# Layernormed graph convolution with degree normalisation, ReLU and a residual

A Trainium2 kernel in raw Bass, and a series of changes to it. Each change is traced through the code, then its result is given.

The kernel normalises `x`, applies ReLU and multiplies by the transposed weight to fill `support`, then walks `adj` in 512 × 512 blocks: 16 column steps `k`, each with 16 visits in groups of four. For a visit SP loads a block into `col[c]`, PE transposes it into `tp`, ACT and DVE split it into `hi` and `lo`, and PE multiplies it by the degree-scaled `s_hi` and `s_lo`, after which DVE adds the product into `acc`. Row degrees are gathered in `part`: ACT sums blocks on and above the diagonal from `row`, DVE sums blocks below it from `col`, and GpSimd raises the totals to the power -0.5. A last loop transposes `acc` back, adds the identity term, scales, applies ReLU and adds `x`. Ordering between engines is by explicit semaphores, whose main-loop counts are mostly built from the visit number `v = k * NB + g * VU + c`.

## The reference

~~~python
import numpy as np
import jax
import jax.numpy as jnp
def _softmax(x, axis=-1):
    return jax.nn.softmax(x, axis=axis)
def _gelu(x):
    return jax.nn.gelu(x, approximate=True)
def _silu(x):
    return jax.nn.silu(x)
def _sigmoid(x):
    return jax.nn.sigmoid(x)
def _layernorm(x, axis=-1, eps=1e-05):
    m = jnp.mean(x, axis=axis, keepdims=True)
    v = jnp.var(x, axis=axis, keepdims=True)
    return (x - m) / jnp.sqrt(v + eps)
def _scatter_add(tgt, idx, src, axis=0):
    return tgt.at[idx].add(src)
def _segment_sum(src, seg, n):
    return jax.ops.segment_sum(src, seg, n)
kernel_name = 'mk_adj_preln_d1_adj_r2_d2340b'
def setup_inputs(seed: int=0):
    np.random.seed(seed)
    _w = jnp.asarray
    def _rec_inputs():
        import jax
        import jax.numpy as jnp
        _gk = jax.random.key(seed)
        x = -0.0005207 + 1.001 * jax.random.normal(jax.random.fold_in(_gk, 1), (8192, 128), jnp.float32)
        _a = jax.random.bernoulli(jax.random.fold_in(_gk, 2), 0.000244141, (8192, 8192))
        _a = jnp.logical_or(_a, jnp.swapaxes(_a, -1, -2))
        _a = jnp.logical_or(_a, jnp.eye(8192, dtype=bool))
        _af = _a.astype(jnp.float32)
        _af = _af * jax.random.uniform(jax.random.fold_in(_gk, 3), (8192, 8192), jnp.float32, 0.05, 1)
        adj = _af
        return (x, adj)
    x, adj = _rec_inputs()
    def _L0_gnn_setup():
        import jax, jax.numpy as jnp
        import numpy as np
        N = 4096
        D_IN = 128
        D_OUT = 128
        key = jax.random.key(seed)
        k1, k2, k3 = jax.random.split(key, 3)
        x = jax.random.normal(k1, (N, D_IN), dtype=jnp.float32)
        adj = jax.random.uniform(k2, (N, N), dtype=jnp.float32)
        W = jax.random.normal(k3, (D_OUT, D_IN), dtype=jnp.float32) * (1.0 / np.sqrt(D_IN))
        return {'x': x, 'adj': adj, 'W': W}
    _L0_gnn_all = _L0_gnn_setup()
    _L0_gnn_in = {k: v for k, v in _L0_gnn_all.items() if k in ('W',)}
    del _L0_gnn_all
    return {'x': x, 'adj': adj, 'L0_gnn_W': _L0_gnn_in['W']}
def reference(x, adj, L0_gnn_W):
    import jax
    import jax.numpy as jnp
    def _L0_gnn_ref(x, adj, W):
        import jax, jax.numpy as jnp
        import numpy as np
        N = 4096
        D_IN = 128
        D_OUT = 128
        A_hat = adj + jnp.eye(adj.shape[0], dtype=adj.dtype)
        d_inv_sqrt = jnp.sum(A_hat, axis=1) ** (-0.5)
        A_norm = d_inv_sqrt[:, None] * A_hat * d_inv_sqrt[None, :]
        support = x @ W.T
        out = A_norm @ support
        return jax.nn.relu(out)
    h = jnp.maximum(_layernorm(x, axis=-1), 0.0)
    x = x + _L0_gnn_ref(h, adj, L0_gnn_W)
    return x
_drawn_inputs = setup_inputs
def setup_inputs(seed=0):
    import zlib
    import numpy as np
    out = dict(_drawn_inputs(seed))
    spreads = {}
    factors = {}
    for name, (base, spread) in spreads.items():
        noise = np.random.default_rng([zlib.crc32(name.encode()), seed]).standard_normal(out[name].shape)
        drawn = base * np.exp(spread * noise) if base else spread * noise
        out[name] = jnp.asarray(drawn.astype(out[name].dtype))
    for name, factor in factors.items():
        out[name] = (out[name] * factor).astype(out[name].dtype)
    return out
~~~

## The kernel

This version passes the check below.

~~~python
import concourse.bass as bass
from concourse import mybir
from contextlib import ExitStack
F32 = mybir.dt.float32
F32R = mybir.dt.float32r
ALU = mybir.AluOpType
ACT = mybir.ActivationFunctionType
AX = mybir.AxisListType
def gnn_kernel(nc: bass.Bass, x: bass.AP, adj: bass.AP, w: bass.AP, out: bass.AP):
    P = 128
    N, D = x.shape
    G = 512
    NB = N // G
    R = G // P
    NT = N // P
    VU = 4
    GROUPS = NB // VU
    XC = 4
    TX = NT // XC
    EPS = 1e-5
    CHAIN_X = TX + 5
    CHAIN_D = 1 + R
    adj_v = adj.rearrange("(i r p) j -> i p r j", r=R, p=P)
    x_v = x.rearrange("(t p) f -> p t f", p=P)
    out_v = out.rearrange("(t p) f -> p t f", p=P)
    ctx = ExitStack()
    with ctx:
        def sb(name, shape, dt=F32):
            return ctx.enter_context(nc.sbuf_tensor(name, shape, dt))
        def pb(name, shape):
            return ctx.enter_context(nc.psum_tensor(name, shape, F32))
        def sem(name):
            return ctx.enter_context(nc.semaphore(name))
        ident = sb("ident", [P, P])
        w_sb = sb("w_sb", [D, D])
        wT = sb("wT", [D, D])
        support = sb("support", [P, NT, D])
        acc = sb("acc", [D, N])
        col = [sb(f"col{i}", [P, R, G]) for i in range(VU)]
        row = [sb(f"row{i}", [P, R, G]) for i in range(2)]
        hi = [sb(f"hi{i}", [P, 2 * G], F32R) for i in range(4)]
        lo = [sb(f"lo{i}", [P, 2 * G], F32R) for i in range(4)]
        s_hi = [sb(f"s_hi{i}", [P, R, D], F32R) for i in range(2)]
        s_lo = [sb(f"s_lo{i}", [P, R, D], F32R) for i in range(2)]
        part = sb("part", [P, NT, NB])
        total = sb("total", [P, R])
        power = sb("power", [P, TX])
        root = sb("root", [P, R])
        dinv = sb("dinv", [P, NT])
        stats = sb("stats", [P, NT, 6])
        mean2 = sb("mean2", [P, NT])
        gap = sb("gap", [P, NT])
        var = sb("var", [P, NT])
        rstd = sb("rstd", [P, NT])
        shift = sb("shift", [P, NT])
        h = [sb(f"h{i}", [P, R, D]) for i in range(2)]
        hT = [sb(f"hT{i}", [D, R * P]) for i in range(2)]
        fin = [sb(f"fin{i}", [D, G]) for i in range(2)]
        y = [sb(f"y{i}", [P, R, D]) for i in range(2)]
        xin = [sb(f"xin{i}", [P, R, D]) for i in range(2)]
        o = [sb(f"o{i}", [P, R, D]) for i in range(2)]
        tp = [pb(f"tp{i}", [P, 2 * G]) for i in range(2)]
        prod = [pb(f"prod{i}", [P, G]) for i in range(2)]
        pre = [pb(f"pre{i}", [P, G]) for i in range(2)]
        ld_w, ident_ok, wT_ps, wT_ok = sem("ld_w"), sem("ident_ok"), sem("wT_ps"), sem("wT_ok")
        ld_x = [sem(f"ld_x{i}") for i in range(XC)]
        ld_col = [sem(f"ld_col{i}") for i in range(VU)]
        ld_row = [sem(f"ld_row{i}") for i in range(2)]
        stats_chain, stats_ok = sem("stats_chain"), sem("stats_ok")
        var_ok, rstd_ok, total_ok, root_ok = sem("var_ok"), sem("rstd_ok"), sem("total_ok"), sem("root_ok")
        h_ok, hT_ps, hT_ok, sup_ps, sup_ok = sem("h_ok"), sem("hT_ps"), sem("hT_ok"), sem("sup_ps"), sem("sup_ok")
        row_done = sem("row_done")
        tp_done, hi_done, lo_done = sem("tp_done"), sem("hi_done"), sem("lo_done")
        prod_done = sem("prod_done")
        bank_free = sem("bank_free")
        degree_chain, s_ready = sem("degree_chain"), sem("s_ready")
        fin_ok, back_done, t_ok, y_ok, o_ok = sem("fin_ok"), sem("back_done"), sem("t_ok"), sem("y_ok"), sem("o_ok")
        ld_xin = [sem(f"ld_xin{i}") for i in range(2)]
        st_out = [sem(f"st_out{i}") for i in range(2)]
        passed = {e: sem(f"passed_{e}") for e in ("sp", "act", "dve", "pool")}
        block = ctx.enter_context(nc.Block())
        def stand(eng, name):
            eng.sem_inc(passed[name], 1)
        def later(k, g, c, ahead):
            g, c = g + (c + ahead) // VU, (c + ahead) % VU
            return (k + 1, g - GROUPS, c) if isinstance(g, int) and g >= GROUPS else (k, g, c)
        def target(k, g, c):
            return (k + 1 + g * VU + c) & (NB - 1)
        def within(value, least, most):
            return value if isinstance(value, int) else value.with_bounds(min_val=least, max_val=most)
        def either(eng, a, b, then, otherwise):
            if isinstance(b, int) and (b <= 0 or isinstance(a, int)):
                if b > 0 and a < b:
                    then()
                elif otherwise is not None:
                    otherwise()
                return
            with eng.If(a < b):
                then()
            if otherwise is not None:
                with eng.Else():
                    otherwise()
        def groups(eng, body):
            with eng.Fori(0, NB // 2 - 1) as k2:
                for par in range(2):
                    k = k2 * 2 + par
                    with eng.Fori(0, GROUPS - 1) as g:
                        body(k, par, g, False, False)
                    body(k, par, GROUPS - 1, True, False)
            for par in range(2):
                k = NB - 2 + par
                with eng.Fori(0, GROUPS - 1) as g:
                    body(k, par, g, False, False)
                body(k, par, GROUPS - 1, True, par == 1)
        @block.sync
        def _(sp):
            def load_row(i, j, c):
                sp.dma_start(row[c][:], adj_v[bass.ds(i, 1), :, :, bass.ds(j * G, G)]
                             .rearrange("a p r c -> (a p) r c")).then_inc(ld_row[c], 16)
            def load_col(k, g, c):
                i = target(k, g, c)
                sp.dma_start(col[c][:], adj_v[bass.ds(i, 1), :, :, bass.ds(k * G, G)]
                             .rearrange("a p r c -> (a p) r c")).then_inc(ld_col[c], 16)
            sp.dma_start(w_sb[:], w).then_inc(ld_w, 16)
            for q in range(XC):
                sp.dma_start(support[:, q * TX:(q + 1) * TX, :], x_v[:, q * TX:(q + 1) * TX, :]).then_inc(ld_x[q], 16)
                if q < 2:
                    load_row(0, q, q)
            with sp.Fori(1, NB // 2) as m:
                for c in range(2):
                    sp.wait_ge(row_done, 2 * m + c - 1)
                    stand(sp, "sp")
                    load_row(0, 2 * m + c, c)
            for c in range(VU):
                load_col(0, 0, c)
            for c in range(2):
                sp.wait_ge(row_done, NB + c - 1)
                load_row(1, 1 + c, c)
            def body(k, par, g, step_end, end):
                for c in range(VU):
                    v = k * NB + g * VU + c
                    if not end:
                        sp.wait_ge(lo_done, 2 * v + 2)
                        stand(sp, "sp")
                        load_col(*later(k, g, c, VU))
                    if end and c >= 2:
                        continue
                    kr, gr, cr = later(k, g, c, 2)
                    s = gr * VU + cr
                    sp.wait_ge(row_done, v + NB + 1)
                    stand(sp, "sp")
                    either(sp, s, NB - 1 - kr,
                           lambda: load_row(within(kr + 1, 1, NB - 1), within(kr + 1 + s, 1, NB - 1), c % 2),
                           lambda: sp.sem_inc(ld_row[c % 2], 16))
            groups(sp, body)
            def load_xin(i, c):
                sp.dma_start(xin[c][:], x_v[:, bass.ds(i * R, R), :]).then_inc(ld_xin[c], 16)
            load_xin(0, 0)
            load_xin(1, 1)
            with sp.Fori(0, NB // 2 - 1) as m:
                for c in range(2):
                    i = 2 * m + c
                    sp.wait_ge(o_ok, i + 1)
                    stand(sp, "sp")
                    sp.dma_start(out_v[:, bass.ds(i * R, R), :], o[c][:]).then_inc(st_out[c], 16)
                    load_xin(i + 2, c)
            for c in range(2):
                i = NB - 2 + c
                sp.wait_ge(o_ok, i + 1)
                sp.dma_start(out_v[:, i * R:(i + 1) * R, :], o[c][:]).then_inc(st_out[c], 16)
            for c in range(2):
                sp.wait_ge(st_out[c], 16 * NB // 2)
        @block.gpsimd
        def _(pool):
            nc.gpsimd.memset(ident[:], 0.0).then_inc(ident_ok, 1)
            pool.wait_ge(ident_ok, 1)
            nc.gpsimd.affine_select(out=ident[:], in_=ident[:], compare_op=ALU.not_equal, fill=1.0, base=0,
                                    pattern=[[-1, P]], channel_multiplier=1).then_inc(ident_ok, 1)
            nc.gpsimd.memset(power[:], -0.5).then_inc(ident_ok, 1)
            pool.wait_ge(ident_ok, 3)
            for q in range(XC):
                pool.wait_ge(var_ok, q + 1)
                ts = slice(q * TX, (q + 1) * TX)
                nc.gpsimd.tensor_tensor(rstd[:, ts], var[:, ts], power[:], ALU.pow).then_inc(rstd_ok, 1)
            with pool.Fori(0, NB) as k:
                pool.wait_ge(total_ok, k + 1)
                stand(pool, "pool")
                nc.gpsimd.tensor_tensor(root[:], total[:], power[:, :R], ALU.pow).then_inc(root_ok, 1)
            pool.wait_ge(bank_free, 2 + NB * NB)
            for c in range(2):
                nc.gpsimd.tensor_copy(fin[c][:], acc[:, c * G:(c + 1) * G]).then_inc(fin_ok, 1)
            with pool.Fori(1, NB // 2) as m:
                for c in range(2):
                    pool.wait_ge(t_ok, 2 * m + c - 1)
                    nc.gpsimd.tensor_copy(fin[c][:], acc[:, bass.ds((2 * m + c) * G, G)]).then_inc(fin_ok, 1)
        @block.tensor
        def _(pe):
            pe.wait_ge(ident_ok, 2)
            pe.wait_ge(ld_w, 16)
            nc.tensor.transpose(prod[0][:, :D], w_sb[:], ident[:]).then_inc(wT_ps, 1)
            def h_transpose(b, c):
                pe.wait_ge(h_ok, R * (b + 1))
                for r in range(R):
                    ins = nc.tensor.transpose(pre[0][:, r * P:(r + 1) * P], h[c][:, r, :], ident[:])
                ins.then_inc(hT_ps, 1)
            def h_product(b, c):
                pe.wait_ge(hT_ok, b + 1)
                for r in range(R):
                    ins = nc.tensor.matmul(pre[1][:, r * D:(r + 1) * D], hT[c][:, r * P:(r + 1) * P], wT[:],
                                           start=True, stop=True)
                ins.then_inc(sup_ps, 1)
            pe.wait_ge(wT_ok, 1)
            h_transpose(0, 0)
            h_product(0, 0)
            h_transpose(1, 1)
            with pe.Fori(0, NB // 2 - 1) as m:
                for c in (1, 0):
                    b = 2 * m + 2 - c
                    pe.wait_ge(sup_ok, b)
                    h_product(b, c)
                    h_transpose(b + 1, 1 - c)
            pe.wait_ge(sup_ok, NB - 1)
            h_product(NB - 1, 1)
            def transposes(k, g, c, half):
                if half == 0:
                    pe.wait_ge(ld_col[c], 16 * (k * GROUPS + g + 1))
                for jj in range(2):
                    j = 2 * half + jj
                    for r in range(R):
                        ins = nc.tensor.transpose(tp[half][:, jj * G + r * P:jj * G + (r + 1) * P],
                                                  col[c][:, r, j * P:(j + 1) * P], ident[:])
                ins.then_inc(tp_done, 1)
            transposes(0, 0, 0, 0)
            transposes(0, 0, 0, 1)
            def body(k, par, g, step_end, end):
                for c in range(VU):
                    v = k * NB + g * VU + c
                    for half in range(2):
                        pe.wait_ge(lo_done, 2 * v + half + 1)
                        if not (end and c == VU - 1):
                            transposes(*later(k, g, c, 1), half)
                        if half == 0:
                            pe.wait_ge(bank_free, v + 1)
                            if c == 0:
                                pe.wait_ge(s_ready, k + 1)
                        a = (2 * c + half) % 4
                        for jj in range(2):
                            j = 2 * half + jj
                            at = slice(jj * G, (jj + 1) * G)
                            for n, (s, m) in enumerate(((s_hi, hi), (s_lo, hi), (s_hi, lo))):
                                ins = nc.tensor.matmul(prod[c % 2][:], s[par][:, j, :], m[a][:, at],
                                                       start=(j == 0 and n == 0), stop=(j == R - 1 and n == 2))
                    ins.then_inc(prod_done, 1)
            groups(pe, body)
            with pe.Fori(0, NB // 2) as m:
                for c in range(2):
                    pe.wait_ge(fin_ok, 2 * m + c + 1)
                    for r in range(R):
                        ins = nc.tensor.transpose(prod[c][:, r * D:(r + 1) * D], fin[c][:, r * P:(r + 1) * P], ident[:])
                    ins.then_inc(back_done, 1)
        @block.scalar
        def _(act):
            def row_sums(i, j, c):
                for r in range(R):
                    ins = nc.scalar.activation(row[c][:, r, :], row[c][:, r, :], ACT.Copy,
                                               accum_out=part[:, bass.ds(i * R + r, 1), bass.ds(j, 1)]
                                               .rearrange("p a b -> p (a b)"))
                return ins
            def layernorm(b, c):
                act.wait_ge(stats_ok, b // (TX // R) + 1)
                for r in range(R):
                    t = b * R + r
                    nc.scalar.activation(h[c][:, r, :], support[:, bass.ds(t, 1), :].rearrange("p a f -> p (a f)"),
                                         ACT.Relu, bias=shift[:, bass.ds(t, 1)],
                                         scale=rstd[:, bass.ds(t, 1)]).then_inc(h_ok, 1)
            layernorm(0, 0)
            layernorm(1, 1)
            with act.Fori(1, NB // 2) as m:
                for c in range(2):
                    act.wait_ge(hT_ps, 2 * m + c - 1)
                    layernorm(2 * m + c, c)
            act.wait_ge(hT_ok, NB)
            with act.Fori(0, NB // 2) as m:
                for c in range(2):
                    act.wait_ge(ld_row[c], 16 * (m + 1))
                    row_sums(0, 2 * m + c, c).then_inc(row_done, 1)
            def body(k, par, g, step_end, end):
                for c in range(VU):
                    s = g * VU + c
                    v = k * NB + s
                    act.wait_ge(bank_free, v + 1)
                    for half in range(2):
                        act.wait_ge(tp_done, 2 * v + half + 1)
                        nc.scalar.activation(hi[(2 * c + half) % 4][:], tp[half][:], ACT.Copy).then_inc(hi_done, 1)
                    act.wait_ge(ld_row[c % 2], 16 * (NB // 2 * (k + 1) + g * (VU // 2) + c // 2 + 1))
                    stand(act, "act")
                    either(act, s, NB - 1 - k,
                           lambda: row_sums(within(k + 1, 1, NB - 1), within(k + 1 + s, 1, NB - 1), c % 2)
                           .then_inc(row_done, 1),
                           lambda: nc.scalar.activation(row[c % 2][:, 0, 0:1], row[c % 2][:, 0, 0:1], ACT.Copy)
                           .then_inc(row_done, 1))
            groups(act, body)
            with act.Fori(0, NB // 2) as m:
                for c in range(2):
                    i = 2 * m + c
                    act.wait_ge(t_ok, i + 1)
                    for r in range(R):
                        ins = nc.scalar.activation(y[c][:, r, :], y[c][:, r, :], ACT.Relu,
                                                   scale=dinv[:, bass.ds(i * R + r, 1)])
                    ins.then_inc(y_ok, 1)
        @block.vector
        def _(dve):
            for n in range(2):
                nc.vector.memset(acc[:, n * (N // 2):(n + 1) * (N // 2)], 0.0).then_inc(bank_free, 1)
            dve.wait_ge(wT_ps, 1)
            nc.vector.tensor_copy(wT[:], prod[0][:, :D]).then_inc(wT_ok, 1)
            for q in range(XC):
                dve.wait_ge(ld_x[q], 16)
                done = q * CHAIN_X
                with dve.Fori(q * TX, (q + 1) * TX) as t:
                    nc.vector.bn_stats(stats[:, bass.ds(t, 1), :].rearrange("p a s -> p (a s)"),
                                       support[:, bass.ds(t, 1), :].rearrange("p a f -> p (a f)")).then_inc(stats_chain, 1)
                dve.wait_ge(stats_chain, done + TX)
                ts = slice(q * TX, (q + 1) * TX)
                even, odd = stats[:, ts, 0:3], stats[:, ts, 3:6]
                nc.vector.tensor_tensor(mean2[:, ts], even[:, :, 1], odd[:, :, 1], ALU.add).then_inc(stats_chain, 1)
                nc.vector.tensor_tensor(gap[:, ts], even[:, :, 1], odd[:, :, 1], ALU.subtract).then_inc(stats_chain, 1)
                nc.vector.tensor_tensor(var[:, ts], even[:, :, 2], odd[:, :, 2], ALU.add).then_inc(stats_chain, 1)
                dve.wait_ge(stats_chain, done + TX + 2)
                nc.vector.scalar_tensor_tensor(out=gap[:, ts], in0=gap[:, ts], scalar=D / 4, in1=gap[:, ts],
                                               op0=ALU.mult, op1=ALU.mult).then_inc(stats_chain, 1)
                dve.wait_ge(stats_chain, done + TX + 4)
                nc.vector.tensor_tensor(var[:, ts], var[:, ts], gap[:, ts], ALU.add).then_inc(stats_chain, 1)
                dve.wait_ge(stats_chain, done + CHAIN_X)
                nc.vector.tensor_scalar(var[:, ts], var[:, ts], 1 / D, EPS, ALU.mult, ALU.add).then_inc(var_ok, 1)
                dve.wait_ge(rstd_ok, q + 1)
                nc.vector.scalar_tensor_tensor(out=shift[:, ts], in0=mean2[:, ts], scalar=-0.5, in1=rstd[:, ts],
                                               op0=ALU.mult, op1=ALU.mult).then_inc(stats_ok, 1)
            def hT_out(b, c):
                dve.wait_ge(hT_ps, b + 1)
                nc.vector.tensor_copy(hT[c][:], pre[0][:]).then_inc(hT_ok, 1)
            def support_out(b):
                dve.wait_ge(sup_ps, b + 1)
                nc.vector.tensor_copy(support[:, bass.ds(b * R, R), :].rearrange("p a f -> p (a f)"),
                                      pre[1][:]).then_inc(sup_ok, 1)
            hT_out(0, 0)
            with dve.Fori(0, NB // 2 - 1) as m:
                for c in (1, 0):
                    b = 2 * m + 2 - c
                    hT_out(b, c)
                    support_out(b - 1)
            hT_out(NB - 1, 1)
            support_out(NB - 2)
            support_out(NB - 1)
            def scale_support(i, par):
                done = i * CHAIN_D
                nc.vector.tensor_reduce(total[:], part[:, bass.ds(i * R, R), :], AX.X, ALU.add).then_inc(degree_chain, 1)
                dve.wait_ge(degree_chain, done + 1)
                nc.vector.tensor_scalar(total[:], total[:], 1.0, None, ALU.add).then_inc(total_ok, 1)
                dve.wait_ge(root_ok, i + 1)
                nc.vector.tensor_copy(dinv[:, bass.ds(i * R, R)], root[:])
                for r in range(R):
                    nc.vector.tensor_scalar(s_hi[par][:, r, :],
                                            support[:, bass.ds(i * R + r, 1), :].rearrange("p a f -> p (a f)"),
                                            root[:, r:r + 1], None, ALU.mult).then_inc(degree_chain, 1)
                for r in range(R):
                    dve.wait_ge(degree_chain, done + 2 + r)
                    ins = nc.vector.scalar_tensor_tensor(
                        out=s_lo[par][:, r, :],
                        in0=support[:, bass.ds(i * R + r, 1), :].rearrange("p a f -> p (a f)"),
                        scalar=root[:, r:r + 1], in1=s_hi[par][:, r, :].bitcast(F32),
                        op0=ALU.mult, op1=ALU.subtract)
                ins.then_inc(s_ready, 1)
            def block_sums(k, g, c):
                i = target(k, g, c)
                dve.wait_ge(ld_col[c], 16 * (k * GROUPS + g + 1))
                stand(dve, "dve")
                either(dve, g * VU + c, NB - 1 - k, lambda: nc.vector.tensor_reduce(
                    part[:, bass.ds(i * R, R), bass.ds(k, 1)].rearrange("p r a -> p (r a)"),
                    col[c][:], AX.X, ALU.add), None)
            def remainder(k, g, c, half):
                dve.wait_ge(hi_done, 2 * (k * NB + g * VU + c) + half + 1)
                a = (2 * c + half) % 4
                nc.vector.tensor_tensor(lo[a][:], tp[half][:], hi[a][:].bitcast(F32), ALU.subtract).then_inc(lo_done, 1)
            dve.wait_ge(row_done, NB)
            scale_support(0, 0)
            block_sums(0, 0, 0)
            remainder(0, 0, 0, 0)
            remainder(0, 0, 0, 1)
            def body(k, par, g, step_end, end):
                for c in range(VU):
                    v = k * NB + g * VU + c
                    if step_end and not end and c == VU - 1:
                        dve.wait_ge(row_done, (NB - 1) * k + 2 * NB - 1)
                        scale_support(k + 1, 1 - par)
                    if not (end and c == VU - 1):
                        following = later(k, g, c, 1)
                        block_sums(*following)
                        remainder(*following, 0)
                        remainder(*following, 1)
                    i = target(k, g, c)
                    dve.wait_ge(prod_done, v + 1)
                    nc.vector.tensor_tensor(acc[:, bass.ds(i * G, G)], prod[c % 2][:], acc[:, bass.ds(i * G, G)],
                                            ALU.add).then_inc(bank_free, 1)
            groups(dve, body)
            with dve.Fori(0, NB // 2) as m:
                for c in range(2):
                    i = 2 * m + c
                    dve.wait_ge(back_done, i + 1)
                    for r in range(R):
                        t = i * R + r
                        ins = nc.vector.scalar_tensor_tensor(
                            out=y[c][:, r, :], in0=support[:, bass.ds(t, 1), :].rearrange("p a f -> p (a f)"),
                            scalar=dinv[:, bass.ds(t, 1)], in1=prod[c][:, r * D:(r + 1) * D],
                            op0=ALU.mult, op1=ALU.add)
                    ins.then_inc(t_ok, 1)
                    dve.wait_ge(y_ok, i + 1)
                    dve.wait_ge(ld_xin[c], 16 * (m + 1))
                    dve.wait_ge(st_out[c], 16 * m)
                    nc.vector.tensor_tensor(o[c][:], y[c][:], xin[c][:], ALU.add).then_inc(o_ok, 1)
_INS = ['x', 'adj', 'L0_gnn_W']
_OUTS = [((8192, 128), 'float32')]
def kernel(**inputs):
    import numpy as _np
    import concourse.bacc as _bacc
    from concourse import mybir as _mybir
    from concourse.bass_utils import run_bass_kernel_spmd as _run
    nc = _bacc.Bacc("TRN2", target_bir_lowering=False, num_devices=1)
    arrays, args = {}, []
    for name in _INS:
        a = _np.ascontiguousarray(inputs[name])
        arrays[f"in_{name}_dram"] = a
        args.append(nc.dram_tensor(f"in_{name}_dram", a.shape, _mybir.dt.from_np(a.dtype), kind="ExternalInput").ap())
    for i, (shape, dtype) in enumerate(_OUTS):
        dt = _mybir.dt.from_np(_np.dtype(dtype))
        args.append(nc.dram_tensor(f"out_{i}_dram", shape, dt, kind="ExternalOutput").ap())
    gnn_kernel(nc, *args)
    r = _run(nc, [arrays], core_ids=[0])
    got = tuple(r.results[0][f"out_{i}_dram"] for i in range(len(_OUTS)))
    return got[0]
~~~

## The check

Each version is built for the chip and then run in the instruction-level simulator with its race detector on. The run must end, and the outputs must be finite and agree with the reference within bounds. A version can fail by a data race (a PSUM bank conflict among them), a semaphore race, a deadlock, NaN or inf, wrong values, a read of memory that it has not written, or a refusal by the build. The simulator fills memory that was never written with NaN and refuses most reads of bytes that still belong to an earlier tile.

## Change 1, to the kernel above

This one passes the check and is taken as given; some later changes start from it.

~~~diff
--- before.py
+++ after.py
@@ -55,6 +55,7 @@
         shift = sb("shift", [P, NT])
         h = [sb(f"h{i}", [P, R, D]) for i in range(2)]
         hT = [sb(f"hT{i}", [D, R * P]) for i in range(2)]
+        unread = [h[0].rearrange("p r d -> p (r d)"), h[1].rearrange("p r d -> p (r d)"), hT[0], hT[1]]
         fin = [sb(f"fin{i}", [D, G]) for i in range(2)]
         y = [sb(f"y{i}", [P, R, D]) for i in range(2)]
         xin = [sb(f"xin{i}", [P, R, D]) for i in range(2)]
@@ -65,7 +66,7 @@
         ld_w, ident_ok, wT_ps, wT_ok = sem("ld_w"), sem("ident_ok"), sem("wT_ps"), sem("wT_ok")
         ld_x = [sem(f"ld_x{i}") for i in range(XC)]
         ld_col = [sem(f"ld_col{i}") for i in range(VU)]
-        ld_row = [sem(f"ld_row{i}") for i in range(2)]
+        ld_row = [sem(f"ld_row{i}") for i in range(VU)]
         stats_chain, stats_ok = sem("stats_chain"), sem("stats_ok")
         var_ok, rstd_ok, total_ok, root_ok = sem("var_ok"), sem("rstd_ok"), sem("total_ok"), sem("root_ok")
         h_ok, hT_ps, hT_ok, sup_ps, sup_ok = sem("h_ok"), sem("hT_ps"), sem("hT_ok"), sem("sup_ps"), sem("sup_ok")
@@ -129,7 +130,6 @@
             with sp.Fori(1, NB // 2) as m:
                 for c in range(2):
                     sp.wait_ge(row_done, 2 * m + c - 1)
-                    stand(sp, "sp")
                     load_row(0, 2 * m + c, c)
             for c in range(VU):
                 load_col(0, 0, c)
@@ -141,7 +141,6 @@
                     v = k * NB + g * VU + c
                     if not end:
                         sp.wait_ge(lo_done, 2 * v + 2)
-                        stand(sp, "sp")
                         load_col(*later(k, g, c, VU))
                     if end and c >= 2:
                         continue
@@ -161,7 +160,6 @@
                 for c in range(2):
                     i = 2 * m + c
                     sp.wait_ge(o_ok, i + 1)
-                    stand(sp, "sp")
                     sp.dma_start(out_v[:, bass.ds(i * R, R), :], o[c][:]).then_inc(st_out[c], 16)
                     load_xin(i + 2, c)
             for c in range(2):
~~~

## Change 2, on top of change 1

~~~diff
--- before.py
+++ after.py
@@ -55,7 +55,6 @@
         shift = sb("shift", [P, NT])
         h = [sb(f"h{i}", [P, R, D]) for i in range(2)]
         hT = [sb(f"hT{i}", [D, R * P]) for i in range(2)]
-        unread = [h[0].rearrange("p r d -> p (r d)"), h[1].rearrange("p r d -> p (r d)"), hT[0], hT[1]]
         fin = [sb(f"fin{i}", [D, G]) for i in range(2)]
         y = [sb(f"y{i}", [P, R, D]) for i in range(2)]
         xin = [sb(f"xin{i}", [P, R, D]) for i in range(2)]
@@ -63,10 +62,11 @@
         tp = [pb(f"tp{i}", [P, 2 * G]) for i in range(2)]
         prod = [pb(f"prod{i}", [P, G]) for i in range(2)]
         pre = [pb(f"pre{i}", [P, G]) for i in range(2)]
+        waste = pre[0]
         ld_w, ident_ok, wT_ps, wT_ok = sem("ld_w"), sem("ident_ok"), sem("wT_ps"), sem("wT_ok")
         ld_x = [sem(f"ld_x{i}") for i in range(XC)]
         ld_col = [sem(f"ld_col{i}") for i in range(VU)]
-        ld_row = [sem(f"ld_row{i}") for i in range(VU)]
+        ld_row = [sem(f"ld_row{i}") for i in range(2)]
         stats_chain, stats_ok = sem("stats_chain"), sem("stats_ok")
         var_ok, rstd_ok, total_ok, root_ok = sem("var_ok"), sem("rstd_ok"), sem("total_ok"), sem("root_ok")
         h_ok, hT_ps, hT_ok, sup_ps, sup_ok = sem("h_ok"), sem("hT_ps"), sem("hT_ok"), sem("sup_ps"), sem("sup_ok")
@@ -260,7 +260,7 @@
         def _(act):
             def row_sums(i, j, c):
                 for r in range(R):
-                    ins = nc.scalar.activation(row[c][:, r, :], row[c][:, r, :], ACT.Copy,
+                    ins = nc.scalar.activation(waste[:], row[c][:, r, :], ACT.Copy,
                                                accum_out=part[:, bass.ds(i * R + r, 1), bass.ds(j, 1)]
                                                .rearrange("p a b -> p (a b)"))
                 return ins
~~~

The change removes `unread`, returns `ld_row` to two semaphores, and sends the elementwise output of `row_sums` to `waste`, an alias of the PSUM tensor `pre[0]`. Two things are to be checked: whether every transpose into `pre[0]` and its copy in `hT_out` finish before `row_sums` first writes `waste`, and whether successive writes of `waste` are ordered with no wait between them.

`h_transpose` runs 1 + 1 + 7 × 2 = 16 times, and `hT_out` runs 1 + 7 × 2 + 1 = 16 times, each call copying `pre[0]` behind `hT_ps` and adding one to `hT_ok`. `act.wait_ge(hT_ok, NB)`, with `NB` equal to 16, stands ahead of the loop that first calls `row_sums`. Every transpose into `pre[0]` and every copy out of it is therefore finished.

`row_sums` issues four activations, and each writes all of `waste[:]`, 128 × 512 elements. `.then_inc(row_done, 1)` sits on the fourth alone, and the wait ahead of them, `act.wait_ge(ld_row[c], 16 * (m + 1))`, concerns the DMA. In the first call, `r` = 0 writes `waste` and `r` = 1 writes the same elements. The counts waited on so far cover the 64 layernorm activations, through `h_ok`, `hT_ps` and `hT_ok`, but not the `r` = 0 write.

The race detector meets two unordered writes of `pre[0]`. Only the check's rule is broken: `waste` feeds no result and each sum has its own `part` element, so a chip would not be harmed.

Verdict: it fails with a data race.

Result: the version failed with a data race.

~~~text
RaceCondition: Single-core race (core 0)
WRITE(pre0) without proper synchronization with prior op WRITE(pre0) which is Activation instruction #65, but this WRITE is only synchronized with Activation instructions through #64.
Prior Instruction I-2764 : ACT Activation out=[dt.float32@pre0_set:[[512, 128], [1, 512]], dt.float32@part_set:R[Activation_tmp_2762][[1024, 128], [1, 1]]] in=[dt.float32@row0_set:[[2048, 128], [1, 512]], 0, 1, 0] func=ActivationFunctionType.Copy 
Current Instruction I-2771 : ACT Activation out=[dt.float32@pre0_set:[[512, 128], [1, 512]], dt.float32@part_set:R[Activation_tmp_2769][[1024, 128], [1, 1]]] in=[dt.float32@row0_set+512:[[2048, 128], [1, 512]], 0, 1, 0] func=ActivationFunctionType.Copy 
~~~

## Change 3, on top of change 1

~~~diff
--- before.py
+++ after.py
@@ -37,7 +37,7 @@
         support = sb("support", [P, NT, D])
         acc = sb("acc", [D, N])
         col = [sb(f"col{i}", [P, R, G]) for i in range(VU)]
-        row = [sb(f"row{i}", [P, R, G]) for i in range(2)]
+        row = [sb(f"row{i}", [P, R, G]) for i in range(VU)]
         hi = [sb(f"hi{i}", [P, 2 * G], F32R) for i in range(4)]
         lo = [sb(f"lo{i}", [P, 2 * G], F32R) for i in range(4)]
         s_hi = [sb(f"s_hi{i}", [P, R, D], F32R) for i in range(2)]
@@ -55,7 +55,6 @@
         shift = sb("shift", [P, NT])
         h = [sb(f"h{i}", [P, R, D]) for i in range(2)]
         hT = [sb(f"hT{i}", [D, R * P]) for i in range(2)]
-        unread = [h[0].rearrange("p r d -> p (r d)"), h[1].rearrange("p r d -> p (r d)"), hT[0], hT[1]]
         fin = [sb(f"fin{i}", [D, G]) for i in range(2)]
         y = [sb(f"y{i}", [P, R, D]) for i in range(2)]
         xin = [sb(f"xin{i}", [P, R, D]) for i in range(2)]
@@ -66,7 +65,7 @@
         ld_w, ident_ok, wT_ps, wT_ok = sem("ld_w"), sem("ident_ok"), sem("wT_ps"), sem("wT_ok")
         ld_x = [sem(f"ld_x{i}") for i in range(XC)]
         ld_col = [sem(f"ld_col{i}") for i in range(VU)]
-        ld_row = [sem(f"ld_row{i}") for i in range(VU)]
+        ld_row = [sem(f"ld_row{i}") for i in range(2)]
         stats_chain, stats_ok = sem("stats_chain"), sem("stats_ok")
         var_ok, rstd_ok, total_ok, root_ok = sem("var_ok"), sem("rstd_ok"), sem("total_ok"), sem("root_ok")
         h_ok, hT_ps, hT_ok, sup_ps, sup_ok = sem("h_ok"), sem("hT_ps"), sem("hT_ok"), sem("sup_ps"), sem("sup_ok")
~~~

The change allocates `VU` buffers for `row` instead of two, removes the list `unread`, and returns `ld_row` to two semaphores. Two things are to be checked: whether all SBUF tensors still fit in a partition with the larger `row`, and whether every index into `row` and `ld_row` in `load_row`, `row_sums` and `body` names a buffer and semaphore that match.

Per partition, `support` and `acc` take 32,768 bytes each, the four `col` buffers take 32,768 together, and `row` at four buffers of 8,192 takes another 32,768, which makes 131,072. `hi` and `lo` add 32,768; `s_hi`, `s_lo` and `part` add 12,288; the pairs `h`, `hT`, `fin`, `y`, `xin` and `o` add 24,576. `ident`, `w_sb`, `wT`, `stats` and the small statistics add 4,704. The sum is 205,408 bytes. The Trainium skill's page "SBUF — State Buffer" gives about 208 KiB usable, 212,992 bytes, so the tensors fit.

`load_row` uses one `c` for both `row[c]` and `ld_row[c]`. Its callers pass `q` under `if q < 2`, `c` from `range(2)`, or `c % 2`. ACT waits on `ld_row[c]` with `c` from `range(2)` and on `ld_row[c % 2]`, and calls `row_sums` with the same index; the placeholder uses `row[c % 2]`, and SP's substitute increment goes to `ld_row[c % 2]`. Every index is 0 or 1, so buffer and semaphore match, two semaphores suffice, and `row[2]` and `row[3]` stay idle.

Verdict: it passes the check.

Result: the version passed the check.

## Change 4, on top of change 3

~~~diff
--- before.py
+++ after.py
@@ -37,7 +37,7 @@
         support = sb("support", [P, NT, D])
         acc = sb("acc", [D, N])
         col = [sb(f"col{i}", [P, R, G]) for i in range(VU)]
-        row = [sb(f"row{i}", [P, R, G]) for i in range(VU)]
+        row = [sb(f"row{i}", [P, R, G]) for i in range(2)]
         hi = [sb(f"hi{i}", [P, 2 * G], F32R) for i in range(4)]
         lo = [sb(f"lo{i}", [P, 2 * G], F32R) for i in range(4)]
         s_hi = [sb(f"s_hi{i}", [P, R, D], F32R) for i in range(2)]
@@ -373,16 +373,16 @@
                 dve.wait_ge(ld_col[c], 16 * (k * GROUPS + g + 1))
                 stand(dve, "dve")
                 either(dve, g * VU + c, NB - 1 - k, lambda: nc.vector.tensor_reduce(
-                    part[:, bass.ds(i * R, R), bass.ds(k, 1)].rearrange("p r a -> p (r a)"),
-                    col[c][:], AX.X, ALU.add), None)
+                    part[:, bass.ds(i * R, R // 2), bass.ds(k, 1)].rearrange("p r a -> p (r a)"),
+                    col[c][:, 0:R // 2, :], AX.X, ALU.add), None)
             def remainder(k, g, c, half):
                 dve.wait_ge(hi_done, 2 * (k * NB + g * VU + c) + half + 1)
                 a = (2 * c + half) % 4
                 nc.vector.tensor_tensor(lo[a][:], tp[half][:], hi[a][:].bitcast(F32), ALU.subtract).then_inc(lo_done, 1)
             dve.wait_ge(row_done, NB)
             scale_support(0, 0)
+            remainder(0, 0, 0, 0)
             block_sums(0, 0, 0)
-            remainder(0, 0, 0, 0)
             remainder(0, 0, 0, 1)
             def body(k, par, g, step_end, end):
                 for c in range(VU):
~~~

The change returns `row` to two buffers, makes `block_sums` reduce `R // 2` of the `R` row tiles, and moves the first `remainder` ahead of the first `block_sums`. Two things are to be checked: whether every `part` element that `scale_support` reduces has been written, and whether each `block_sums` read of `col` finishes before the `lo_done` count that lets `load_col` overwrite it.

`scale_support(i, par)` reduces `part[:, bass.ds(i * R, R), :]`, four row tiles by 16 column blocks. For i = 0, `row_sums(0, j, c)` fills all 64 elements per partition. For i = 1, ACT's `row_sums` in step k = 0 covers column blocks 1 to 15 for all four tiles, and column block 0 is left to `block_sums`. That call now writes `part[:, bass.ds(i * R, R // 2), bass.ds(k, 1)]`, which for i = 1 and k = 0 is tiles 4 and 5. Tiles 6 and 7 at column 0 stay unwritten.

At the end of step 0, behind `row_done` at 31, `scale_support(1, 1)` reduces tiles 4 to 7 over all 16 columns, and two of the 64 elements per partition have never been written. The simulator refuses that read.

The reordered start is harmless. The `load_col` that refills `col[0]` waits for `lo_done` at 2, whose second increment is `remainder(0, 0, 0, 1)`. DVE still issues it after `block_sums(0, 0, 0)`, and the Trainium skill's page "PSUM — Partial Sum Buffer" states that VectorE's queue is strict FIFO.

Verdict: it reads memory that it has not written, or goes out of bounds.

Result: the version read memory that it had not written, or went out of bounds.

~~~text
RuntimeError: Attempt to read data for sbuf tensor part (id: 29) accessed memory that's partially uninitialized
~~~

## Change 5, on top of change 3

~~~diff
--- before.py
+++ after.py
@@ -37,7 +37,7 @@
         support = sb("support", [P, NT, D])
         acc = sb("acc", [D, N])
         col = [sb(f"col{i}", [P, R, G]) for i in range(VU)]
-        row = [sb(f"row{i}", [P, R, G]) for i in range(VU)]
+        row = [sb(f"row{i}", [P, R, G]) for i in range(2)]
         hi = [sb(f"hi{i}", [P, 2 * G], F32R) for i in range(4)]
         lo = [sb(f"lo{i}", [P, 2 * G], F32R) for i in range(4)]
         s_hi = [sb(f"s_hi{i}", [P, R, D], F32R) for i in range(2)]
@@ -62,6 +62,7 @@
         tp = [pb(f"tp{i}", [P, 2 * G]) for i in range(2)]
         prod = [pb(f"prod{i}", [P, G]) for i in range(2)]
         pre = [pb(f"pre{i}", [P, G]) for i in range(2)]
+        waste = pre[0]
         ld_w, ident_ok, wT_ps, wT_ok = sem("ld_w"), sem("ident_ok"), sem("wT_ps"), sem("wT_ok")
         ld_x = [sem(f"ld_x{i}") for i in range(XC)]
         ld_col = [sem(f"ld_col{i}") for i in range(VU)]
@@ -294,7 +295,7 @@
                     either(act, s, NB - 1 - k,
                            lambda: row_sums(within(k + 1, 1, NB - 1), within(k + 1 + s, 1, NB - 1), c % 2)
                            .then_inc(row_done, 1),
-                           lambda: nc.scalar.activation(row[c % 2][:, 0, 0:1], row[c % 2][:, 0, 0:1], ACT.Copy)
+                           lambda: nc.scalar.activation(waste[:, 0:1], ident[:, 0:1], ACT.Copy)
                            .then_inc(row_done, 1))
             groups(act, body)
             with act.Fori(0, NB // 2) as m:
~~~

The change returns `row` to two buffers and makes the placeholder activation copy a column of `ident` into `waste`, an alias of `pre[0]`, instead of copying within `row`. Two things are to be checked: whether the scalar engine's read of `ident` is ordered after its `affine_select`, and whether each placeholder write of `waste` is ordered after all earlier accesses to `pre[0]`.

The `affine_select` raises `ident_ok` to 2, and PE does `pe.wait_ge(ident_ok, 2)` before any transpose. The transposes give `hT_ps`, the copies give `hT_ok`, and ACT waits for `hT_ok` at 16 before its visits. The read of `ident` is ordered, and so are the earlier transposes and copies of `pre[0]`.

The placeholder runs when `s >= NB - 1 - k`. Step 0 has one, at s = 15. Step 1 has two in succession, s = 14 and s = 15, visits v = 30 and v = 31, and both write `waste[:, 0:1]`. Before its write, visit 31 waits for `bank_free` at 32, which is two memsets plus the adds of visits 0 to 29. It waits for `tp_done` at 64, which follows `lo_done` at 62 and so ACT's second `hi` copy of visit 30, issued before that visit's placeholder. It waits for `ld_row[1]` at 384, which SP releases behind `row_done` at 46, visit 29's count.

None of these covers visit 30's placeholder, so the two writes of `pre[0]` race. Only the check's rule is broken: both write the same `ident` column and `waste` feeds no result, so a chip is unharmed.

Verdict: it fails with a data race.

Result: the version failed with a data race.

~~~text
RaceCondition: Single-core race (core 0)
WRITE(pre0) without proper synchronization with prior op WRITE(pre0) which is Activation instruction #308, but this WRITE is only synchronized with Activation instructions through #307.
Prior Instruction I-3944 : ACT Activation out=[dt.float32@pre0_set:[[512, 128], [1, 1]]] in=[dt.float32@ident_set:[[128, 128], [1, 1]], 0, 1, 0] func=ActivationFunctionType.Copy  update:S[row_done]++1
Current Instruction I-4010 : ACT Activation out=[dt.float32@pre0_set:[[512, 128], [1, 1]]] in=[dt.float32@ident_set:[[128, 128], [1, 1]], 0, 1, 0] func=ActivationFunctionType.Copy  update:S[row_done]++1
~~~
